# A change to a kernel

A Trainium2 kernel in raw Bass. Each change is traced through the code before it is run; then its result is given, and at the end why.

## The inputs

From the reference program:

~~~python
kernel_name = 'mk_xattn_ffn_d1_seqx_r2_2a6144'
~~~

The reference program's inputs, by name, type and shape:

~~~text
x: float32 [1, 4096, 512]
ctx_1024: float32 [1, 3202, 512]
L0_xattn_Wk: float32 [512, 512]
L0_xattn_Wv: float32 [512, 512]
L0_xattn_bv: float32 [512]
L0_xattn_Wq: float32 [512, 512]
L0_xattn_bq: float32 [512]
L0_xattn_Wo: float32 [512, 512]
L0_xattn_bo: float32 [512]
L0_ffn_w_router: float32 [512, 16]
L0_ffn_w_fc: float32 [16, 512, 256]
L0_ffn_w_gate: float32 [16, 512, 256]
L0_ffn_w_proj: float32 [16, 256, 512]
~~~

## The kernel

This version passes the check below. Parts that the changes do not touch are left out, as marked.

~~~python
from contextlib import ExitStack
import concourse.bass as bass
from concourse import mybir
ALU = mybir.AluOpType
ACT = mybir.ActivationFunctionType
AX_X = mybir.AxisListType.X
F32, F16, BF16, I32 = mybir.dt.float32, mybir.dt.float16, mybir.dt.bfloat16, mybir.dt.int32
P = 128
EPS = 1e-5
XN_S = 2.0 ** 10
W_S = 2.0 ** 10
CTX_S = 2.0 ** 7
# ... lines 13 to 22 left out
def build(nc, x, ctx_in, Wk, Wv, bv, Wq, bq, Wo, bo, w_router, w_fc, w_gate, w_proj, out):
    _, T, D = x.shape
    S = ctx_in.shape[1]
    E, _, H = w_fc.shape
    KT = D // P
    NT = T // P
# ... lines 29 to 32 left out
    CAP = 2 * T // E
    SM = float(D) ** -0.5
    assert D == 512 and 0 < TAIL <= 42 and CAP == 512 and NK == 3 * NG + 1 and H == 2 * P
# ... lines 36 to 38 left out
    q_dram = nc.dram_tensor("q_dram", [NT, KT, P, 2 * P], F16, kind="Internal").ap()
    x1_dram = nc.dram_tensor("x1_dram", [NT, P, D], F32, kind="Internal").ap()
    rows_dram = nc.dram_tensor("rows_dram", [T, 2 * D], F16, kind="Internal").ap()
    TW = 16
    tbl_dram = nc.dram_tensor("tbl_dram", [2 * E * CAP, TW], F32, kind="Internal").ap()
    eo_dram = nc.dram_tensor("eo_dram", [E * CAP, D], F32, kind="Internal").ap()
    with ExitStack() as whole:
        def sem(name):
            return whole.enter_context(nc.semaphore(name))
# ... lines 48 to 60 left out
        with ExitStack() as attn:
            S_PAD = -(-S // 16) * 16
            kT = sb("kT", [P, 2 * KT, S_PAD], F16, attn)
            vv = sb("vv", [P, NK, 2, D], F16, attn)
            v_tail = sb("v_tail", [3 * TAIL, D], F16, attn)
# ... lines 66 to 69 left out
def setup(nc, v):
    sb, sem = v["sb"], v["sem"]
    x_t, ctx2, q_dram, tbl_dram, TW = (v[n] for n in ("x_t", "ctx2", "q_dram", "tbl_dram", "TW"))
    Wk, Wv, bv, Wq, bq, Wo, bo = (v[n] for n in ("Wk", "Wv", "bv", "Wq", "bq", "Wo", "bo"))
    D, S, KT, NT, G4, NG, NK, TAIL, E, CAP = (v[n] for n in ("D", "S", "KT", "NT", "G4", "NG", "NK", "TAIL", "E", "CAP"))
    ident, nhalf, eps_c, bo_row, s_const = (v[n] for n in ("ident", "nhalf", "eps_c", "bo_row", "s_const"))
    kT, vv, v_tail = v["kT"], v["vv"], v["v_tail"]
    with ExitStack() as c:
        x_raw = sb("x_raw", [P, G4, D], F32, c)
        xs = sb("xs", [P, 2, D], F32, c)
        x16 = sb("x16", [P, 2, 2 * D], F16, c)
        c16 = sb("c16", [P, 2, 2 * D], F16, c)
        xnT = sb("xnT", [P, 2, 2 * KT, G4 * P], F16, c)
        q_f = sb("q_f", [P, 2, G4 * P], F32, c)
        q_st = sb("q_st", [P, 2, G4, 2, P], F16, c)
        m_w = sb("m_w", [P, KT, 2, D], F16, c)
        g_w = sb("g_w", [P, KT, 2, D], F16, c)
# ... lines 87 to 101 left out
        ZW = E * CAP * TW // P // 4
        zrow = sb("zrow", [P, ZW], F32, c)
        tail_f = sb("tail_f", [TAIL, D], F32, c)
        tail_hi = sb("tail_hi", [TAIL, D], F16, c)
        tail_lo = sb("tail_lo", [TAIL, D], F16, c)
# ... lines 107 to 149 left out
        with nc.Block() as block:
            @block.sync
            def _(sp):
# ... lines 153 to 180 left out
                def step(g, b, next_x, more_x, more_c):
                    for k in range(G4):
                        if k < 3:
                            sp.wait_ge(c_lo, 3 * g + k + 1)
                            if more_c:
                                load_c(3 * (g + 1) + k, k)
                            elif k == 0:
                                load_c(NK - 1, 0)
                            transpose_c(3 * g + k, k, (b + k) % 2)
                        elif not more_c:
                            sp.wait_ge(c_lo, NK)
                            transpose_c(NK - 1, 0, 0)
                        if k == 0 and (not isinstance(g, int) or g > 0):
                            store_q(g - 1, G4 - 1)
                        if next_x:
                            sp.wait_ge(x_lo, G4 * (g + 1) + k + 1)
                            if more_x:
                                load_x(G4 * (g + 2) + k, k)
                            transpose_x(k, 1 - b)
                        if k > 0:
                            store_q(g, k - 1)
                step(0, 0, True, True, True)
                with sp.Fori(1, NG - 3, 2) as g:
# ... lines 204 to 212 left out
            def _(pool):
# ... lines 214 to 232 left out
                def step(g, more_x, last_x):
                    for k in range(G4):
                        if more_x and not (last_x and k == G4 - 1):
                            deviation(G4 * (g + 1) + k + 1)
                        q_low(g, k)
                with pool.Fori(0, NG - 2) as g:
# ... lines 239 to 242 left out
            def _(act):
# ... lines 244 to 248 left out
                n_zero = P * ZW // TW
# ... lines 250 to 267 left out
                def q_float(g, k):
                    act.wait_ge(mm_pe, 2 * KT + G4 * g + k + 1)
                    if k >= 2 or not isinstance(g, int) or g > 0:
# ... lines 271 to 297 left out
                def step(g, b, more_x, last_x):
                    for k in range(G4):
                        if k < 2:
                            ctx_high(g, k + 1, (b + k + 1) % 2)
                        elif k == 3:
                            ctx_high(g + 1, 0, 1 - b)
                        if more_x and not (last_x and k == G4 - 1):
                            x_high(g + 1 if k < G4 - 1 else g + 2, (k + 1) % G4, (k + 1) % 2)
                        q_float(g, k)
                        if k > 0:
                            values_high(3 * g + k - 1, k - 1)
                step(0, 0, True, False)
                with act.Fori(1, NG - 3, 2) as g:
# ... lines 311 to 320 left out
            def _(dve):
# ... lines 322 to 382 left out
                def step(g, b, more_x, last_x):
                    for k in range(G4):
                        tile = more_x and not (last_x and k == G4 - 1)
                        n, slot = G4 * (g + 1) + k + 1, (k + 1) % G4
                        if tile:
                            stats(n, slot, 16 * (g + 2 if k < G4 - 1 else g + 3))
                        if k != 2:
                            c = k + 1 if k < 2 else k
                            ctx_low(3 * g + c, c % 3, (b + c) % 2)
                        if tile:
                            normed(n, slot)
                            x_low(n, slot % 2)
                        q_high(g, k)
                        if k > 0:
                            values_low(3 * g + k - 1, k - 1)
                step(0, 0, True, False)
                with dve.Fori(1, NG - 3, 2) as g:
# ... lines 400 to 406 left out
            def _(pe):
# ... lines 408 to 468 left out
                def step(g, b):
                    for k in range(G4):
                        q_mm(g, k, b)
                        if k > 0:
                            values(3 * g + k - 1, k - 1, g)
                step(0, 0)
                with pe.Fori(1, NG - 1, 2) as g:
# ... lines 476 to 479 left out
def wait_for(engine, semaphore, n):
    if not isinstance(n, int) or n > 0:
        engine.wait_ge(semaphore, n)
def attend(nc, v):
    sb, sem = v["sb"], v["sem"]
    x_t, q_dram, x1_dram, rows_dram, w_router = (v[n] for n in ("x_t", "q_dram", "x1_dram", "rows_dram", "w_router"))
    tbl_dram, TW = v["tbl_dram"], v["TW"]
    D, S, KT, NT, NK, TAIL, E, CAP, SM = (v[n] for n in ("D", "S", "KT", "NT", "NK", "TAIL", "E", "CAP", "SM"))
# ... lines 488 to 493 left out
    with ExitStack() as c_:
        def buf(name, shape, dt):
            return sb(name, shape, dt, c_)
        qt = buf("qt", [P, KT, 2 * P], F16)
        s_sb = buf("s_sb", [P, S], F32)
        p_sb = buf("p_sb", [P, S], F32)
        p_hl = buf("p_hl", [P, 2, NK * P], F16)
        pT = buf("pT", [P, 2, NK, P], F16)
# ... lines 502 to 507 left out
        th16 = buf("th16", [P, TAIL], F16)
        tail3 = buf("tail3", [P, 3, TAIL], F32)
        tailT = buf("tailT", [3 * TAIL, P], F16)
        x_in = buf("x_in", [P, D], F32)
# ... lines 512 to 514 left out
        row16 = buf("row16", [P, 2 * D], F16)
        xrT = buf("xrT", [P, 2 * KT, P], F16)
        w_r16 = buf("w_r16", [P, KT, 2, E], F16)
# ... lines 518 to 532 left out
        before = buf("before", [P, P], BF16)
# ... lines 534 to 542 left out
        tok_all = buf("tok_all", [P, NT, TW], F32)
        tok = buf("tok", [P, TW], F32)
# ... lines 545 to 586 left out
        with nc.Block() as block:
            @block.sync
            def _(sp):
                def load_q(t):
                    sp.dma_start(qt[:], q_dram[bass.ds(t, 1)].rearrange("a k p c -> p (a k) c")).then_inc(q_in, 16)
                def load_x(t):
                    sp.dma_start(x_in[:], x_t[bass.ds(t, 1)].rearrange("a p c -> p (a c)")).then_inc(x_ld, 16)
# ... lines 594 to 596 left out
                def store_rows(t):
                    sp.wait_ge(xs_lo, t + 1)
                    wait_for(sp, lg_pe, t)
                    if isinstance(t, int):
                        sp.dma_start_transpose(xrT[:], row16[:]).then_inc(xr_in, 16)
                    sp.dma_start(rows_dram[bass.ds(P * t, P), :], row16[:]).then_inc(r_out, 16)
                    if not isinstance(t, int):
# ... lines 604 to 618 left out
                def step(t, post, more):
                    transpose_p(t, True)
                    if post:
                        store_x1(t - 1)
                        store_rows(t - 1)
                    if more:
                        sp.wait_ge(sc_pe, NCH * (t + 2))
                        load_q(t + 2)
                step(0, False, True)
                step(1, True, True)
                with sp.Fori(2, NT - 2) as t:
# ... lines 630 to 638 left out
            def _(pool):
                pool.memset(before[:], 1.0).then_inc(a_const, 1)
# ... lines 641 to 648 left out
                pool.iota(tok_all[:], [[P, NT], [0, TW]], base=0, channel_multiplier=1,
                          allow_small_or_imprecise_dtypes=True).then_inc(a_const, 1)
                pool.wait_ge(a_const, 9)
                pool.affine_select(out=before[:], in_=before[:], compare_op=ALU.is_gt, fill=0.0, base=0,
                                   pattern=[[1, P]], channel_multiplier=-1).then_inc(a_const, 1)
                def add_bias(t):
                    pool.wait_ge(x_ld, 16 * (t + 1))
                    wait_for(pool, x1_rdy, t)
                    pool.tensor_tensor(xb[:], x_in[:], bo_row[:], ALU.add).then_inc(xb_rdy, 1)
# ... lines 658 to 662 left out
                def scatter(t):
# ... lines 664 to 670 left out
                    for k in range(2):
                        pool.indirect_dma_start(tbl_dram, bass.IndirectOffsetOnAxis(ap=idx[:, k:k + 1], axis=0),
                                                tok[:], None, bounds_check=2 * E * CAP - 1,
                                                oob_is_err=False).then_inc(scat, 16)
                def step(t):
                    deviation(t - 1)
                    add_bias(t)
                    scatter(t - 1)
                add_bias(0)
                step(1)
                with pool.Fori(2, NT) as t:
# ... lines 682 to 686 left out
            def _(act):
                def exponentials(t):
                    act.wait_ge(bias_rdy, t + 1)
                    if not isinstance(t, int) or t > 0:
# ... lines 691 to 707 left out
                def step(t, post, more):
                    if post:
                        rows_high(t - 1)
                    if more:
                        exponentials(t + 1)
                    if post:
                        router_sum(t - 1)
# ... lines 715 to 719 left out
                with act.Fori(2, NT - 1) as t:
# ... lines 721 to 726 left out
            def _(dve):
# ... lines 728 to 816 left out
                def step(t, post, more):
                    if post:
                        residual(t - 1)
                    inverse(t)
                    for c in range(NCH if more else 0):
                        evacuate(t + 1, c)
                        if c == 2:
                            if post:
                                normed(t - 1)
                                rows_low(t - 1)
                            tail_in(t)
                    if not more:
                        normed(t - 1)
                        rows_low(t - 1)
                        tail_in(t)
                    if more:
                        bias(t + 1)
                    if post:
                        route(t - 1)
                    if more:
                        low(t + 1)
                    if post:
                        place(t - 1)
# ... lines 840 to 849 left out
                with dve.Fori(2, NT - 1) as t:
# ... lines 851 to 860 left out
            def _(pe):
# ... lines 862 to 864 left out
                    wait_for(pe, sc_ev, NCH * t if c < 3 else NCH * t + c - 2)
                    for k in range(KT):
                        q_hi, q_lo = qt[:, k, 0:P], qt[:, k, P:2 * P]
                        lo, hi = 512 * c, 512 * c + width[c]
                        last = three_passes(pe, sc[c % 3][:, 0:width[c]], (q_hi, q_lo),
                                            (kT[:, k, lo:hi], kT[:, KT + k, lo:hi]), k == 0, k == KT - 1)
                    last.then_inc(sc_pe, 1)
                def tail_T(t):
                    pe.wait_ge(tail_rdy, t + 1)
                    wait_for(pe, tl_rdy, t)
                    pe.transpose(ps_l[0:3 * TAIL, 0:P], tail3[:].rearrange("p a k -> p (a k)"), ident[:]).then_inc(tl_pe, 1)
                def times_values(t, post, more):
                    wait_for(pe, x1_rdy, t)
                    pe.wait_ge(pT_in, 32 * (t + 1))
                    for k in range(NK):
                        three_passes(pe, acc[:], (pT[:, 0, k, :], pT[:, 1, k, :]), (vv[:, k, 0, :], vv[:, k, 1, :]),
                                     k == 0, False)
                        if post and not more and k == NK // 3:
                            logits(t - 1)
                        if post and k == (NK // 2 if more else NK - 4):
                            places(t - 1)
                    pe.wait_ge(tl_rdy, t + 1)
                    pe.matmul(acc[:], tailT[:], v_tail[:], start=False, stop=True).then_inc(pv_pe, 1)
                def logits(t):
                    pe.wait_ge(xr_in, 16 * (t + 1))
                    wait_for(pe, idx_rdy, t)
                    for k in range(KT):
                        pe.matmul(ps_m[:, 0:2 * E], xrT[:, k, :], w_r16[:, k].rearrange("p h e -> p (h e)"),
                                  start=(k == 0), stop=False)
                    for k in range(KT):
                        last = pe.matmul(ps_m[:, 0:E], xrT[:, KT + k, :], w_r16[:, k, 0, :],
                                         start=False, stop=(k == KT - 1))
                    last.then_inc(lg_pe, 1)
                def places(t):
                    pe.wait_ge(oh_rdy, t + 1)
                    pe.matmul(ps_m[:, 0:2 * E], before[:], oh[:].rearrange("p k e -> p (k e)"), start=True, stop=False)
                    pe.matmul(ps_m[:, 0:2 * E], ones_b[:], acc_oh[:].rearrange("p k e -> p (k e)"),
                              start=False, stop=True).then_inc(pos_pe, 1)
                def step(t, post, more):
                    for c in range(NCH if more else 0):
                        scores(t + 1, c)
                        if c == 1:
                            tail_T(t)
                    if not more:
                        tail_T(t)
                    if post and more:
                        logits(t - 1)
                    times_values(t, post, more)
                for c in range(NCH):
                    scores(0, c)
                pe.wait_ge(a_const, 10)
                pe.wait_ge(wr_lo, 1)
                step(0, False, True)
                step(1, True, True)
                with pe.Fori(2, NT - 1) as t:
                    step(t, True, True)
                step(NT - 1, True, False)
                logits(NT - 1)
                places(NT - 1)
                pe.wait_ge(idx_rdy, NT)
                pe.matmul(ps_t[:, 0:E], ones_b[:], acc_oh[:, 0, :], start=True, stop=True).then_inc(tot_pe, 1)
def experts(nc, v):
    sb, sem = v["sb"], v["sem"]
    w_fc, w_gate, w_proj, out_t = (v[n] for n in ("w_fc", "w_gate", "w_proj", "out_t"))
    x1_dram, rows_dram, eo_dram = (v[n] for n in ("x1_dram", "rows_dram", "eo_dram"))
    tbl_dram, TW, T, ident = v["tbl_dram"], v["TW"], v["T"], v["ident"]
    D, KT, NT, E, CAP, H = (v[n] for n in ("D", "KT", "NT", "E", "CAP", "H"))
    R12, PP, M12, SE, OH2, tot1 = (v[n] for n in ("R12", "PP", "M12", "SE", "OH2", "tot1"))
    J = CAP // P
    HT = H // P
    XT = NT // E
    SETS, PER = 4, 2
    with ExitStack() as c_:
        def buf(name, shape, dt):
            return sb(name, shape, dt, c_)
        x1s = buf("x1s", [P, NT, D], F32)
        crow = buf("crow", [P, NT, 2], F32)
        pw = buf("pw", [P, NT, 2], F32)
        ee = buf("ee", [P, NT, 2], F32)
        tmp2 = buf("tmp2", [P, NT, 2], F32)
# ... lines 945 to 957 stand in the diff
        raw_p = buf("raw_p", [P, HT, D], F32)
        wg = buf("wg", [P, 2, KT, 2, H], F16)
        wf = buf("wf", [P, 2, KT, 2, H], F16)
        wp = buf("wp", [P, 2, HT, 2, D], F16)
        th = buf("th", [P, HT, CAP], F32)
        hf = buf("hf", [P, HT, CAP], F32)
        hT = buf("hT", [P, 2, HT, 2, CAP], F16)
        o_sb = buf("o_sb", [P, J, D], F32)
# ... lines 966 to 971 stand in the diff
        tbl_in = sem("tbl_in")
        tbl_pe = sem("tbl_pe")
        grow_rdy = sem("grow_rdy")
        crow_rdy = sem("crow_rdy")
        pe2 = sem("pe2")
        d_rdy = sem("d_rdy")
# ... lines 978 to 989 stand in the diff
        o_pe, o_ev = sem("o_pe"), sem("o_ev")
        o_out = [sem(f"o_out{i}") for i in range(J)]
        c_in = [sem(f"c_in{i}") for i in range(SETS)]
        c_use = sem("c_use")
        y_out = sem("y_out")
        with nc.Block() as block:
            @block.sync
            def _(sp):
                def load_gf(e):
                    sp.dma_start(raw_g[:], w_gate[bass.ds(e, 1)].rearrange("a (k p) h -> p (a k) h", p=P)).then_inc(wg_in, 16)
                    sp.dma_start(raw_f[:], w_fc[bass.ds(e, 1)].rearrange("a (k p) h -> p (a k) h", p=P)).then_inc(wf_in, 16)
                def load_p(e):
                    sp.dma_start(raw_p[:], w_proj[bass.ds(e, 1)].rearrange("a (k p) d -> p (a k) d", p=P)).then_inc(wp_in, 16)
                def store(e, j):
                    sp.wait_ge(o_ev, J * e + j + 1)
                    sp.dma_start(eo_dram[bass.ds(CAP * e + P * j, P), :], o_sb[:, j, :]).then_inc(o_out[j], 16)
                for h in range(2):
                    sp.dma_start(tbl[:, h, :], tbl_dram[h * E * CAP:(h + 1) * E * CAP].rearrange("(m c) w -> m (c w)", c=P))\
                      .then_inc(tbl_in, 16)
                load_gf(0)
                load_p(0)
                def load_x1(first):
# ... lines 1012 to 1026 stand in the diff
                    if before:
                        for j in range(J):
                            store(e - 1, j)
                    if more_p:
                        sp.wait_ge(wpl, e + 1)
                        load_p(e + 1)
# ... lines 1033 to 1048 stand in the diff
                    sp.wait_ge(c_use, n + 1)
                    sp.dma_start(out_t[bass.ds(PER * n, PER)].rearrange("n p d -> p n d"),
                                 x1s[:, bass.ds(PER * n, PER), :]).then_inc(y_out, 16)
                sp.wait_ge(y_out, 16 * (NT // PER))
            @block.gpsimd
            def _(pool):
# ... lines 1055 to 1067 stand in the diff
                        for k in range(2):
                            pool.indirect_dma_start(got[:, n % SETS, 2 * j + k, :], None, eo_dram,
                                                    bass.IndirectOffsetOnAxis(ap=cidx[:, PER * n + j, k:k + 1], axis=0),
                                                    bounds_check=E * CAP - 1, oob_is_err=False).then_inc(c_in[n % SETS], 16)
                pool.wait_ge(grow_rdy, 1)
                for e in range(E):
                    gather(e)
                pool.wait_ge(crow_rdy, 1)
                for j in range(J):
                    pool.wait_ge(o_out[j], 16 * E)
                for n in range(NT // PER):
                    collect(n)
            @block.scalar
            def _(act):
                def gf_high(e, b):
                    wait_for(act, u_pe, 4 * (e - 1))
                    act.wait_ge(wg_in, 16 * (e + 1))
                    act.activation(wg[:, b, :, 0, :], raw_g[:], ACT.Copy, scale=W_S).then_inc(wgh, 1)
                    act.wait_ge(wf_in, 16 * (e + 1))
                    act.activation(wf[:, b, :, 0, :], raw_f[:], ACT.Copy, scale=W_S).then_inc(wgh, 1)
                def p_high(e, b):
                    wait_for(act, o_pe, J * (e - 1))
                    act.wait_ge(wp_in, 16 * (e + 1))
                    act.activation(wp[:, b, :, 0, :], raw_p[:], ACT.Copy, scale=W_S).then_inc(wph, 1)
                def gate_tanh(e, h):
                    act.wait_ge(u_pe, 4 * e + 2 * h + 1)
                    wait_for(act, h_rdy, 2 * e)
                    act.activation(th[:, h, :], pg[2 * h][:], ACT.Tanh, scale=0.5 / (XN_S * W_S)).then_inc(th_rdy, 1)
                def out_rows(e, j):
                    act.wait_ge(o_pe, J * e + j + 1)
                    wait_for(act, o_out[j], 16 * e)
                    act.activation(o_sb[:, j, :], po[j][:], ACT.Copy, scale=1.0 / (H_S * W_S)).then_inc(o_ev, 1)
                act.wait_ge(d_rdy, 1)
                act.activation(tmp2[:, :, 1], tmp2[:, :, 0], ACT.Exp).then_inc(pe2, 1)
                gf_high(0, 0)
                def step(e, b, down, more):
                    if more:
                        gf_high(e + 1, 1 - b)
                    gate_tanh(e, 0)
                    gate_tanh(e, 1)
                    p_high(e, b)
                    if down:
                        for j in range(J):
                            out_rows(e - 1, j)
                step(0, 0, False, True)
                step(1, 1, True, True)
                with act.Fori(1, E // 2 - 1) as m:
                    for b in range(2):
                        step(2 * m + b, b, True, True)
                step(E - 2, 0, True, True)
                step(E - 1, 1, True, False)
                for j in range(J):
                    out_rows(E - 1, j)
                act.wait_ge(o_ev, J * E)
            @block.vector
            def _(dve):
                def gf_low(e, b):
                    for raw, w, n in ((raw_g, wg, 1), (raw_f, wf, 2)):
                        dve.wait_ge(wgh, 2 * e + n)
                        dve.scalar_tensor_tensor(out=w[:, b, :, 1, :], in0=raw[:], scalar=W_S, in1=w[:, b, :, 0, :],
                                                 op0=ALU.mult, op1=ALU.subtract).then_inc(wgl, 1)
                def p_low(e, b):
                    dve.wait_ge(wph, e + 1)
                    dve.scalar_tensor_tensor(out=wp[:, b, :, 1, :], in0=raw_p[:], scalar=W_S, in1=wp[:, b, :, 0, :],
                                             op0=ALU.mult, op1=ALU.subtract).then_inc(wpl, 1)
                def hidden(e, h, b):
                    dve.wait_ge(th_rdy, 2 * e + h + 1)
                    dve.scalar_tensor_tensor(out=hf[:, h, :], in0=th[:, h, :], scalar=1.0, in1=pg[2 * h][:],
                                             op0=ALU.add, op1=ALU.mult)
                    dve.drain()
                    dve.wait_ge(u_pe, 4 * e + 2 * h + 2)
                    dve.scalar_tensor_tensor(out=hf[:, h, :], in0=pg[2 * h + 1][:], scalar=0.5 * H_S / (XN_S * W_S) ** 2,
                                             in1=hf[:, h, :], op0=ALU.mult, op1=ALU.mult)
                    dve.drain()
                    wait_for(dve, o_pe, J * (e - 1))
                    dve.tensor_copy(hT[:, b, h, 0, :], hf[:, h, :])
                    dve.drain()
                    dve.tensor_tensor(hT[:, b, h, 1, :], hf[:, h, :], hT[:, b, h, 0, :], ALU.subtract).then_inc(h_rdy, 1)
                dve.wait_ge(e_const, 1)
                dve.tensor_tensor(cmp[:], rr[:], tot1[:].unsqueeze(2).to_broadcast([P, E, J]), ALU.is_ge)
                dve.wait_ge(tbl_pe, 1)
                lower = pg[0][:, 0:E * J].rearrange("p (e j) -> p e j", j=J)
                dve.tensor_copy(up_t[:], pg[0][:, E * J:2 * E * J])
                dve.drain()
                dve.tensor_tensor(grow[:], up_t[:].rearrange("p (e j) -> p e j", j=J), lower, ALU.subtract)
                dve.drain()
                dve.tensor_tensor(cmp[:], cmp[:], grow[:], ALU.mult)
                dve.drain()
                dve.tensor_tensor(gidx[:], cmp[:], lower, ALU.add).then_inc(grow_rdy, 1)
                dve.tensor_tensor(tmp2[:, :, 0], M12[:, :, 1], M12[:, :, 0], ALU.subtract).then_inc(d_rdy, 1)
                gf_low(0, 0)
                dve.tensor_scalar(ee[:], R12[:], -float(CAP), float(E * CAP), ALU.mult, ALU.add)
                dve.tensor_scalar(t1m[:], tot1[:], float(CAP - 1), None, ALU.min)
                dve.drain()
                dve.tensor_tensor(sel2[:], OH2[:], t1m[:].unsqueeze(1).to_broadcast([P, NT, E]), ALU.mult)
                dve.drain()
                dve.reduce_sum(tsel[:], sel2[:], AX_X)
                dve.scalar_tensor_tensor(out=crow[:, :, 0], in0=PP[:, :, 0], scalar=float(CAP - 1), in1=ee[:, :, 0],
                                         op0=ALU.min, op1=ALU.add)
                dve.tensor_scalar(crow[:, :, 1], PP[:, :, 1], -1.0, float(CAP - 1), ALU.mult, ALU.add)
                dve.drain()
                dve.tensor_tensor(crow[:, :, 1], crow[:, :, 1], tsel[:], ALU.max)
                dve.reciprocal(pw[:, :, 0], SE[:])
                dve.wait_ge(pe2, 1)
                dve.drain()
                dve.tensor_tensor(crow[:, :, 1], crow[:, :, 1], ee[:, :, 1], ALU.add)
                dve.tensor_tensor(pw[:, :, 1], tmp2[:, :, 1], pw[:, :, 0], ALU.mult)
                dve.drain()
                dve.tensor_copy(cidx[:], crow[:]).then_inc(crow_rdy, 1)
                def step(e, b, more):
                    if more:
                        gf_low(e + 1, 1 - b)
                    hidden(e, 0, b)
                    hidden(e, 1, b)
                    p_low(e, b)
                for b in range(2):
                    step(b, b, True)
                with dve.Fori(1, E // 2 - 1) as m:
                    for b in range(2):
                        step(2 * m + b, b, True)
                step(E - 2, 0, True)
                step(E - 1, 1, False)
                dve.wait_ge(x1_in, 16 * E)
                with dve.Fori(0, NT // (PER * SETS)) as m:
                    for i in range(SETS):
                        n = SETS * m + i
                        dve.tensor_copy(cw[:, i, :], pw[:, bass.ds(PER * n, PER), :].rearrange("p n k -> p (n k)"))
                        dve.drain()
                        dve.wait_ge(c_in[i], 2 * PER * 16 * (m + 1))
                        for q in range(2):
                            for j in range(PER):
                                y = x1s[:, bass.ds(PER * n + j, 1), :].rearrange("p a d -> p (a d)")
                                last = dve.scalar_tensor_tensor(out=y, in0=got[:, i, 2 * j + q, :],
                                                                scalar=cw[:, i, 2 * j + q:2 * j + q + 1], in1=y,
                                                                op0=ALU.mult, op1=ALU.add)
                            if q == 0:
                                dve.drain()
# ... lines 1205 to 1216 stand in the diff
                        last = three_passes(pe, pg[u][:].rearrange("p (j c) -> p j c", c=P),
                                            (w[:, b, k, 0, h * P:(h + 1) * P], w[:, b, k, 1, h * P:(h + 1) * P]),
                                            (xT[:, b, :, 0, k, :], xT[:, b, :, 1, k, :]), k == 0, k == KT - 1)
                    last.then_inc(u_pe, 1)
                def down(e, j, b):
                    if j == 0:
                        pe.wait_ge(h_rdy, 2 * (e + 1))
                        pe.wait_ge(wpl, e + 1)
                    wait_for(pe, o_ev, J * (e - 1) + j + 1)
                    for k in range(HT):
                        last = three_passes(pe, po[j][:],
# ... lines 1228 to 1239 stand in the diff
                                        tbl[:, h, :].rearrange("m (c w) -> m c w", w=TW)[:, :, 0], ident[0:E * J, 0:E * J])
# ... lines 1241 to 1252 stand in the diff
        "L0_xattn_bo", "L0_ffn_w_router", "L0_ffn_w_fc", "L0_ffn_w_gate", "L0_ffn_w_proj"]
def kernel(**inputs):
    import numpy as _np
    import concourse.bacc as _bacc
    from concourse import mybir as _mybir
    from concourse.bass_utils import run_bass_kernel_spmd as _run
    nc = _bacc.Bacc("TRN2", target_bir_lowering=False, num_devices=1)
    arrays, args = {}, []
    for name in _INS:
        a = _np.ascontiguousarray(inputs[name])
        arrays[f"in_{name}_dram"] = a
        args.append(nc.dram_tensor(f"in_{name}_dram", a.shape, _mybir.dt.from_np(a.dtype), kind="ExternalInput").ap())
    out = nc.dram_tensor("out_0_dram", inputs["x"].shape, _mybir.dt.float32, kind="ExternalOutput").ap()
    build(nc, *args, out)
    r = _run(nc, [arrays], core_ids=[0])
    return r.results[0]["out_0_dram"]
~~~

## The check

Each version is built for the chip and then run in the instruction-level simulator with its race detector on. The run must end, and the outputs must be finite and agree with the reference within bounds. A version can fail by a data race, a semaphore race, a deadlock, NaN or inf, wrong values, a read of memory that it has not written, or a refusal by the build. The simulator fills memory that was never written with NaN and refuses most reads of bytes that still belong to an earlier tile. The race detector takes semaphore waits and drains, with what follows from them, as order. Queue order serves between TensorE's matmuls and transposes, except in the row-tile case below; on another engine it does not order a compute instruction's write after an earlier compute instruction's read, whatever the distance. It also counts as data races, when nothing orders them, two engines on one PSUM bank and 32-partition quadrant, reads included; two matmuls from different row tiles of one tiling mode into one bank and quadrant; and two Pool instructions in which different Q7 cores both read or both write the same 16 partitions, the cores being counted from each operand's start partition. A wait on an engine's compute instruction covers its earlier compute instructions. Most reads of SBUF or PSUM bytes last written under another tensor's name are refused, padding included.

## Change 1, to the kernel above

~~~diff
--- before.py
+++ after.py
@@ -945,13 +945,12 @@
         sel2 = buf("sel2", [P, NT, E], F32)
         t1m = buf("t1m", [P, E], F32)
         tsel = buf("tsel", [P, NT], F32)
-        tbl = buf("tbl", [E * J, 2, P * TW], F32)
         up_t = buf("up_t", [P, E * J], F32)
         rr = buf("rr", [P, E, J], F32)
         cmp = buf("cmp", [P, E, J], F32)
         grow = buf("grow", [P, E, J], F32)
         gidx = buf("gidx", [P, E, J], I32)
-        rows = buf("rows", [P, J * 2 * D], F16)
+        rows = buf("rows", [P, 2, J * 2 * D], F16)
         xT = buf("xTe", [P, 2, J, 2, KT, P], F16)
         raw_g = buf("raw_g", [P, KT, H], F32)
         raw_f = buf("raw_f", [P, KT, H], F32)
@@ -966,6 +965,8 @@
         cidx = buf("cidx", [P, NT, 2], I32)
         cw = buf("cw", [P, SETS, PER * 2], F32)
         got = buf("got", [P, SETS, PER * 2, D], F32)
+        assert PER * 2 * D == P * TW
+        tbl = got[0:E * J, 0:2].rearrange("m h a d -> m h (a d)")
         pg = [c_.enter_context(nc.psum_tensor(f"pg{i}", [P, 512], F32)) for i in range(4)]
         po = [c_.enter_context(nc.psum_tensor(f"po{i}", [P, 512], F32)) for i in range(4)]
         e_const = sem("e_const")
@@ -978,12 +979,12 @@
         x1_in = sem("x1_in")
         gf_rdy = sem("gf_rdy")
         g0_in = [sem(f"g0_in{i}") for i in range(J)]
-        g_in = sem("g_in")
+        g_in = [sem(f"g_in{i}") for i in range(2)]
         wg_in, wf_in, wp_in = sem("wg_in"), sem("wf_in"), sem("wp_in")
         wgh, wgl = sem("wgh"), sem("wgl")
         wph, wpl = sem("wph"), sem("wpl")
         x0_in = sem("x0_in")
-        x_in = sem("x_in")
+        x_in = [sem(f"x_in{i}") for i in range(2)]
         u_pe = sem("u_pe")
         th_rdy = sem("th_rdy")
         h_rdy = sem("h_rdy")
@@ -1012,15 +1013,16 @@
                     sp.dma_start(x1s[:, bass.ds(first, XT), :],
                                  x1_dram[bass.ds(first, XT)].rearrange("n p d -> p n d")).then_inc(x1_in, 16)
                 def transpose_rows(b):
-                    sp.dma_start_transpose(xT[:, b].rearrange("p j h k c -> p (j h k) c"), rows[:]).then_inc(x_in, 16)
-                def step(e, b, before, more_gf, more_p):
+                    sp.dma_start_transpose(xT[:, b].rearrange("p j h k c -> p (j h k) c"), rows[:, b]).then_inc(x_in[b], 16)
+                def step(m, b, before, more_gf, more_p):
+                    e = 2 * m + b
                     if more_gf:
                         sp.wait_ge(wgl, 2 * (e + 2))
                         load_gf(e + 2)
                     elif more_p:
                         sp.wait_ge(u_pe, 4 * e)
                     if more_p:
-                        sp.wait_ge(g_in, 16 * J * (e + 1))
+                        sp.wait_ge(g_in[1 - b], 16 * J * (m + 1))
                     load_x1(XT * e)
                     if more_p:
                         transpose_rows(1 - b)
@@ -1033,16 +1035,16 @@
                 for j in range(J):
                     sp.wait_ge(g0_in[j], 16)
                     sp.dma_start_transpose(xT[:, 0, j].rearrange("p h k c -> p (h k) c"),
-                                           rows[:, 2 * D * j:2 * D * (j + 1)]).then_inc(x0_in, 16)
+                                           rows[:, 0, 2 * D * j:2 * D * (j + 1)]).then_inc(x0_in, 16)
                 sp.wait_ge(wgl, 2)
                 load_gf(1)
                 step(0, 0, False, True, True)
-                step(1, 1, True, True, True)
+                step(0, 1, True, True, True)
                 with sp.Fori(1, E // 2 - 1) as m:
                     for b in range(2):
-                        step(2 * m + b, b, True, True, True)
-                step(E - 2, 0, True, False, True)
-                step(E - 1, 1, True, False, False)
+                        step(m, b, True, True, True)
+                step(E // 2 - 1, 0, True, False, True)
+                step(E // 2 - 1, 1, True, False, False)
                 for j in range(J):
                     store(E - 1, j)
                 with sp.Fori(0, NT // PER) as n:
@@ -1055,13 +1057,13 @@
                 pool.iota(rr[:], [[0, E], [P, J]], base=0, channel_multiplier=1,
                           allow_small_or_imprecise_dtypes=True).then_inc(e_const, 1)
                 def gather(e):
-                    if e == 1:
+                    if e == 2:
                         pool.wait_ge(x0_in, 16 * J)
-                    wait_for(pool, x_in, 16 * (e - 1))
+                    wait_for(pool, x_in[e % 2], 16 * ((e - 1) // 2))
                     for j in range(J):
-                        pool.indirect_dma_start(rows[:, 2 * D * j:2 * D * (j + 1)], None, rows_dram,
+                        pool.indirect_dma_start(rows[:, e % 2, 2 * D * j:2 * D * (j + 1)], None, rows_dram,
                                                 bass.IndirectOffsetOnAxis(ap=gidx[:, e, j:j + 1], axis=0),
-                                                bounds_check=T - 1, oob_is_err=False).then_inc(g0_in[j] if e == 0 else g_in, 16)
+                                                bounds_check=T - 1, oob_is_err=False).then_inc(g0_in[j] if e == 0 else g_in[e % 2], 16)
                 def collect(n):
                     wait_for(pool, c_use, n - SETS + 1)
                     for j in range(PER):
@@ -1205,12 +1207,12 @@
                         last.then_inc(c_use, 1)
             @block.tensor
             def _(pe):
-                def up(e, u, b):
-                    h, w = u // 2, (wg, wf)[u % 2]
+                def up(m, b, u):
+                    e, h, w = 2 * m + b, u // 2, (wg, wf)[u % 2]
                     if u == 0:
-                        if isinstance(e, int) and e == 0:
+                        if isinstance(m, int) and m == 0 and b == 0:
                             pe.wait_ge(x0_in, 16 * J)
-                        wait_for(pe, x_in, 16 * e)
+                        wait_for(pe, x_in[b], 16 * (m + b))
                         pe.wait_ge(wgl, 2 * (e + 1))
                         wait_for(pe, h_rdy, 2 * e)
                     for k in range(KT):
@@ -1228,12 +1230,12 @@
                                             (hT[:, b, k, 0, j * P:(j + 1) * P], hT[:, b, k, 1, j * P:(j + 1) * P]),
                                             (wp[:, b, k, 0, :], wp[:, b, k, 1, :]), k == 0, k == HT - 1)
                     last.then_inc(o_pe, 1)
-                def step(e, b, before):
+                def step(m, b, before):
                     for u in range(4):
-                        up(e, u, b)
+                        up(m, b, u)
                     if before:
                         for j in range(J):
-                            down(e - 1, j, 1 - b)
+                            down(2 * m + b - 1, j, 1 - b)
                 pe.wait_ge(tbl_in, 32)
                 for h in range(2):
                     last = pe.transpose(pg[0][:, h * E * J:(h + 1) * E * J],
@@ -1241,12 +1243,10 @@
                 last.then_inc(tbl_pe, 1)
                 pe.wait_ge(grow_rdy, 1)
                 step(0, 0, False)
-                step(1, 1, True)
-                with pe.Fori(1, E // 2 - 1) as m:
+                step(0, 1, True)
+                with pe.Fori(1, E // 2) as m:
                     for b in range(2):
-                        step(2 * m + b, b, True)
-                step(E - 2, 0, True)
-                step(E - 1, 1, True)
+                        step(m, b, True)
                 for j in range(J):
                     down(E - 1, j, 1)
 _INS = ["x", "ctx_1024", "L0_xattn_Wk", "L0_xattn_Wv", "L0_xattn_bv", "L0_xattn_Wq", "L0_xattn_bq", "L0_xattn_Wo",
~~~

### Trace

1. Hunks in order, without judgement.
 - Buffers: `tbl` (16384 bytes per partition) goes away as a buffer. `rows` gains a dimension of 2, from 8192 to 16384 bytes per partition.
 - `tbl` becomes a view of `got[0:E * J, 0:2]`, with an assert.
 - Semaphores: `g_in` and `x_in` become lists of two.
 - SP: `transpose_rows(b)` reads `rows[:, b]` and raises `x_in[b]`. `step` takes `m, b`, and its gather wait becomes `g_in[1 - b] >= 16 * J * (m + 1)`.
 - SP: the x0 transposes read `rows[:, 0, ...]`, and the step calls are rewritten.
 - Pool: `gather` alternates halves. The x0 wait moves from e == 1 to e == 2, and the reuse wait is `x_in[e % 2] >= 16 * ((e - 1) // 2)`.
 - PE: `up(m, b, u)` waits on `x_in[b] >= 16 * (m + b)`. The last two steps are folded into `Fori(1, E // 2)`.

2. Space and semaphore number. Per partition the change is -16384 + 8192 = -8192 bytes, so SBUF shrinks. Two semaphores are added. The total cannot be formed because lists in the left-out lines are unseen; two more are small against the 256 on the core, of which some are reserved.

3. Shape of the new `tbl`. `got` is `[P, 4, 4, 512]`, and the slice `[0:E*J, 0:2]` gives `[EJ, 2, 4, 512]`. Merging `(a d)` gives `[EJ, 2, 2048]`. The assert reads 2*2*512 = 2048 = 128*16, which holds. `a` and `d` are contiguous (step 512, count 4, inner 512), so the merge is a legal view, and partitions stay in dim 0. The DMA source `"(m c) w -> m (c w)"` with c=128 gives [E*CAP/128, 2048] = [EJ, 2048], which matches. PE reads `tbl[:, h, :]` rearranged to `m c w` and takes column 0: the same 64-byte step as before. Both write and read go under the name `got`, so no foreign-name read arises.

4. Can `collect` overwrite `tbl` while PE still reads it, or before the table load lands? `collect(0)` writes `got[:, 0]` after `pool.wait_ge(crow_rdy, 1)`. The DVE raises `crow_rdy` long after `dve.wait_ge(tbl_pe, 1)`. `tbl_pe` comes from the second transpose and covers the first. PE ran after `pe.wait_ge(tbl_in, 32)`, the full count of both loads. The chain load, transpose, DVE, Pool closes both write-after-write and write-after-read.

5. Gather halves and x0 reuse. gather(0) writes `rows[:, 0]` and raises `g0_in[j]`. gather(1) writes `rows[:, 1]`; its reuse wait is 16*(0//2) = 0 and is skipped. Nobody has touched that half in this phase, so dropping the x0 wait there costs nothing. gather(2) rewrites half 0: `if e == 2` waits `x0_in >= 64`, all four x0 transposes, each issued after its `g0_in[j] >= 16`. Both the earlier read and the earlier write are covered.

6. Later gathers.
 - gather(3): `x_in[1] >= 16*(2//2) = 16`; transpose of expert 1 is the first increment of `x_in[1]`.
 - gather(4): `x_in[0] >= 16*(3//2) = 16`; transpose of expert 2 is the first increment of `x_in[0]`.
 - gather(5): `x_in[1] >= 32`, experts 1 and 3.
 - gather(6): `x_in[0] >= 32`, experts 2 and 4.
 - In general, odd e needs (e-1)/2 earlier odd transposes. Even e needs e/2 - 1, and (e-1)//2 equals that. Every reuse waits on the exact previous reader of its half.

7. SP waits on gathers. `step(0,0)` transposes expert 1: `g_in[1] >= 64`, raised by gather(1) with 4*16. `step(0,1)` transposes expert 2: `g_in[0] >= 64`, gather(2) (expert 0 goes to `g0_in`). `step(1,0)`: expert 3, `g_in[1] >= 128`. `step(1,1)`: expert 4, `g_in[0] >= 128`. Last: `step(E//2-1, 0)` wants `g_in[1] >= 64*E/2`, and there are E/2 odd experts. `step(E//2-1, 1)` has more_p False. Counts match.

8. Could one semaphore be filled by mixed DMAs? The Trainium skill's DMA page warns that two in-flight DMAs sharing a semaphore let an early completion fill a later count. On `g_in[1]`, gather(3) is issued only after `x_in[1] >= 16`, hence after SP met `g_in[1] >= 64`. The four DMAs of one gather share it, but the wait is for their full sum. On `x_in[1]`, transpose 3 needs `g_in[1] >= 128`, which needs gather(3), which needs `x_in[1] >= 16`. The same pattern holds on `x_in[0]` and `g_in[0]`. At no point can another generation contribute to a wait, so the parity split is what keeps transposes 1 and 2, now able to overlap, apart.

9. Overlapping transposes. Transpose 1 may now fly with the x0 ones, and 2 with 1. All are issued from SP, one stream; the corruption the skill's DMA page describes is between different streams. Destinations `xT[:, 0]` and `xT[:, 1]` differ.

10. Does anything order transpose(e+1) behind PE's reads of `xT[:, 1 - b]` for expert e-1? SP first waits `wgl >= 2*(e+2)`, so gf_low(e+1) is done. That waited on `wgh` from `gf_high(e+1)`, which waited `u_pe >= 4*e`, i.e. up(e-1) finished. In the step for E-2 the `elif` waits `u_pe >= 4 * e` directly. For expert 2, `step(0,1)` has wgl >= 6, through u_pe >= 4: up(0) is over, and that one had waited for x0_in 64.

11. PE waits. (0,0): value 0 skipped, x0_in taken. (0,1): `x_in[1] >= 16`. (1,0): `x_in[0] >= 16`, expert 2. (1,1): `x_in[1] >= 32`, expert 3. At m = E/2-1: `x_in[0] >= 16*(E/2-1)`, with experts 2..E-2 giving E/2-1; `x_in[1] >= 16*E/2`, with E/2 odd ones. All exact.

12. Loop folding on PE. `Fori(1, E // 2)` runs m = 1..E/2-1, that is experts 2..E-1, all with before=True, same as the removed calls. `down(2 * m + b - 1, j, 1 - b)` has the old numbers: for expert 2, down(1, j, 1) waits `o_ev >= j+1`. The tail `down(E - 1, j, 1)` remains. Other engines' counts are unchanged.

13. Deadlock. Pool's gather(2) needs x0, which needs only gather(0). gather(3) needs transpose 1, which needs gather(1), already issued, plus wgl 4, as before. Each later gather needs a transpose two experts back, a looser need than before. No cycle forms.

14. Transpose source `rows[:, b]` is [128, 4096] fp16 with a contiguous row and start offset 0 or 8192 bytes, a multiple of 32. The gather writes the four 1024-wide quarters of it, so the whole half is written for expert 1. Could an out-of-range index leave half 1 unwritten? gidx picks `lower` or the upper table; whether unfilled slots are zero rests on the left-out setup lines, but the same indices feed the gathers either way, and half 0 already began equally empty for expert 0.

15. Weighing. No fault was found. The riskiest new access is the `collect` write over `tbl` in `got`, closed by `dve.wait_ge(tbl_pe, 1)` ahead of `crow_rdy`. Next is gather(2) into half 0, closed by the moved x0_in wait. The forecast is that this version passes.

Verdict before the run: it passes the check (chance of passing: 93 in 100).

### Result

The version passed the check.

## Why change 1 passed

A near version failed with a semaphore race:

~~~text
SemaphoreRace: SP (I-3877) waits for semaphore $206 g_in >= 64, which can be met by Pool (I-4131) (incremented it to 16), Pool (I-4134) (incremented it to 32), Pool (I-4137) (incremented it to 48), Pool (I-4140) (incremented it to 64) and also by Pool (I-4144) (incremented it to 80), Pool (I-4147) (incremented it to 96), Pool (I-4150) (incremented it to 112), Pool (I-4153) (incremented it to 128): on hardware the wait may pass after either.
~~~

From that version to this one (the hunks that bear on the fault; 3 others are left out):

~~~diff
--- before.py
+++ after.py
@@ -980,10 +980,10 @@
         gf_rdy = sem("gf_rdy")
         g0_in = [sem(f"g0_in{i}") for i in range(J)]
-        g_in = sem("g_in")
+        g_in = [sem(f"g_in{i}") for i in range(2)]
         wg_in, wf_in, wp_in = sem("wg_in"), sem("wf_in"), sem("wp_in")
         wgh, wgl = sem("wgh"), sem("wgl")
         wph, wpl = sem("wph"), sem("wpl")
         x0_in = sem("x0_in")
-        x_in = sem("x_in")
+        x_in = [sem(f"x_in{i}") for i in range(2)]
         u_pe = sem("u_pe")
         th_rdy = sem("th_rdy")
@@ -1014,6 +1014,7 @@
                                  x1_dram[bass.ds(first, XT)].rearrange("n p d -> p n d")).then_inc(x1_in, 16)
                 def transpose_rows(b):
-                    sp.dma_start_transpose(xT[:, b].rearrange("p j h k c -> p (j h k) c"), rows[:, b]).then_inc(x_in, 16)
-                def step(e, b, before, more_gf, more_p):
+                    sp.dma_start_transpose(xT[:, b].rearrange("p j h k c -> p (j h k) c"), rows[:, b]).then_inc(x_in[b], 16)
+                def step(m, b, before, more_gf, more_p):
+                    e = 2 * m + b
                     if more_gf:
                         sp.wait_ge(wgl, 2 * (e + 2))
@@ -1022,5 +1023,5 @@
                         sp.wait_ge(u_pe, 4 * e)
                     if more_p:
-                        sp.wait_ge(g_in, 16 * J * (e + 1))
+                        sp.wait_ge(g_in[1 - b], 16 * J * (m + 1))
                     load_x1(XT * e)
                     if more_p:
@@ -1059,9 +1060,9 @@
                     if e == 2:
                         pool.wait_ge(x0_in, 16 * J)
-                    wait_for(pool, x_in, 16 * (e - 2))
+                    wait_for(pool, x_in[e % 2], 16 * ((e - 1) // 2))
                     for j in range(J):
                         pool.indirect_dma_start(rows[:, e % 2, 2 * D * j:2 * D * (j + 1)], None, rows_dram,
                                                 bass.IndirectOffsetOnAxis(ap=gidx[:, e, j:j + 1], axis=0),
-                                                bounds_check=T - 1, oob_is_err=False).then_inc(g0_in[j] if e == 0 else g_in, 16)
+                                                bounds_check=T - 1, oob_is_err=False).then_inc(g0_in[j] if e == 0 else g_in[e % 2], 16)
                 def collect(n):
                     wait_for(pool, c_use, n - SETS + 1)
@@ -1207,10 +1208,10 @@
             @block.tensor
             def _(pe):
-                def up(e, u, b):
-                    h, w = u // 2, (wg, wf)[u % 2]
+                def up(m, b, u):
+                    e, h, w = 2 * m + b, u // 2, (wg, wf)[u % 2]
                     if u == 0:
-                        if isinstance(e, int) and e == 0:
+                        if isinstance(m, int) and m == 0 and b == 0:
                             pe.wait_ge(x0_in, 16 * J)
-                        wait_for(pe, x_in, 16 * e)
+                        wait_for(pe, x_in[b], 16 * (m + b))
                         pe.wait_ge(wgl, 2 * (e + 1))
                         wait_for(pe, h_rdy, 2 * e)
~~~

Giving `rows` two halves lets `gather(2)` start before the transpose of expert 1 has run. Its reuse wait, `wait_for(pool, x_in[e % 2], 16 * ((e - 1) // 2))`, is zero at e = 2, so only `x0_in >= 64` holds it back.

The near version kept one `g_in`. Gather(1) raised it from 16 to 64 and gather(2) could raise it from 80 to 128 before SP passed its `g_in >= 64`. These are the two groups of four increments in the message. The DMA page of the Trainium skill gives the same hazard: early completions of a later DMA can fill an earlier count.

Here `.then_inc(g0_in[j] if e == 0 else g_in[e % 2], 16)` gives gather(2) another semaphore. On `g_in[1]` the next increments are gather(3)'s, issued after `x_in[1] >= 16`. The transpose that raises it follows SP's `g_in[1] >= 64`. Before the change, one semaphore was enough because gather(2) waited for `x_in >= 16`.

PE's wait on `x_in[1] >= 16` is also safe. Transpose 3 follows `wgl >= 8`, which reaches back through `gf_high(3)` to `u_pe >= 8`, after that wait.

`tbl` inside `got` is closed by the DVE's `dve.wait_ge(tbl_pe, 1)` ahead of `crow_rdy`.

On a chip. No chip run of this version is shown, and a pass in the simulator leaves that open.

The trace in hindsight. The forecast was right. Step 8 decided it: gather(3) follows `x_in[1] >= 16`, hence SP's `g_in[1] >= 64`, so each wait has one set of increments.



Step 8 gives the chain for the Pool and SP waits. It also closes PE's waits on `x_in`, because each later increment is ordered after the ones the wait counts; the chain in step 10, through `wgl` and `u_pe`, orders it after the wait as well.

Step 2 left the semaphore total open and step 14 rested on left-out setup lines for the table's empty slots. The pass settles both for the build and the simulator. The near version's message confirms the parity split of `g_in`. That a single `x_in` would also race at PE is likely.

To carry over. When a single buffer becomes two and the producer may run one step further ahead, check each DMA semaphore on that path: a wait must not be reachable by increments of the next step, so either split the semaphore by buffer or show that the next increment follows the wait or the increments that the wait counts.
